# Relational graph attention over destination-sorted edges, with two layer norms

A Trainium2 kernel in Tile, and a series of changes to it. Each change is traced through the code, then its result is given.

Edges sorted by destination are processed in 196 groups of 512, with a flag that sends unsuitable inputs to a general path. A preamble builds key/value rows in `kv_d`, the query rows of the first `QB` blocks in `q_d` and index tables; the main loop then steps over k and makes the later query rows, and each group's rows are gathered on the GpSimd queue into one of `KVB` long-lived `kvs_` buffers. At step g the logits of group g are formed on the Vector engine and stored to `lg_d`; later, per block of nodes, `maxima` reads them back through `ell`, and `spread_m`, `exps` and `weigh` form the weighted values of a group at steps `at_k` - 1 and `at_k`. TensorE spreads queries and maxima over edges with the one-hot tile `hot` and projects the results, and residuals and norms follow per block. Semaphores are derived from tile accesses in program order, and pool slots pass from one tile to the next when the earlier tile's accesses are done.

## The kernel

This version passes the check below. Parts that the changes do not touch are left out, as marked.

~~~python
from contextlib import ExitStack
import concourse.bass as bass
import concourse.tile as tile
from concourse import mybir
from concourse._compat import with_exitstack
from concourse.masks import make_identity
F32 = mybir.dt.float32
BF16 = mybir.dt.bfloat16
I32 = mybir.dt.int32
AF = mybir.ActivationFunctionType
ALU = mybir.AluOpType
AX = mybir.AxisListType
PSUM = bass.MemoryType.PSUM
DRAM = bass.MemoryType.DRAM
P = 128
N = 3125
NT = 25
NP = NT * P
R = 5
HEADS = 8
HD = 16
H = 128
E = 100000
C = 782
EP = P * C
NROW = R * NP
QW = H + HEADS
KVW = 2 * H
SW = H + 2 * HEADS
J = 34
NG = C // J
LN_EPS = 1e-5
BIG = 1e30
NEG4 = -4e9
GE = 512
T = GE // P
NGR = -(-E // GE)
HG = 99
HR = NGR - HG
GP = NGR * GE
WN = 25
WR = WN * R
CATCH_UP = ()
RH = 3
D = 64
LW = HEADS + 1
PW = H + HEADS
FAR = 4000
AHEAD = 2
LAG = 8
LAG_H = 7
HALVED = 0
SR = 250
NSR = E // SR
SB = P * E // N // SR
SPAD = 5
QB = 3
KVB = 21
HELD = 21
KVA = 9
@with_exitstack
def gnn_kernel(
    ctx: ExitStack,
    tc: tile.TileContext,
    x: bass.AP,
    src: bass.AP,
    dst: bass.AP,
    edge_type: bass.AP,
    w_q: bass.AP,
    w_k: bass.AP,
    w_v: bass.AP,
    attn_bias: bass.AP,
    out_w: bass.AP,
    out_b: bass.AP,
    gamma: bass.AP,
    beta: bass.AP,
    out: bass.AP,
):
    nc = tc.nc
    flag = ctx.enter_context(tc.tile_pool(name="flag", bufs=1))
    n_bad_i = flag.tile([1, 1], I32, name="n_bad_i")
    with tc.manual_schedule():
        windowed_path(
            tc, n_bad_i, x, src, dst, edge_type, w_q, w_k, w_v, attn_bias, out_w, out_b,
            gamma, beta, out,
        )
    n_bad = nc.values_load(n_bad_i[0:1, 0:1], min_val=0, max_val=1 << 22)
    with tc.If(n_bad > 0):
        general_path(
            tc, x, src, dst, edge_type, w_q, w_k, w_v, attn_bias, out_w, out_b, gamma, beta, out
        )
def slack(n):
    n = min(n, N)
    e = E * n / N
    return int(5.0 * max(e * (1 - e / E), 0.0) ** 0.5) + 16 if 0 < n < N else 0
def full_at(n, more=0):
    last = E // N * n + slack(n) + more
    return -(-min(E, last) // GE) - 1 if n < N else NGR - 1
def block_of(g, ends=tuple(P * (b + 1) for b in range(NT))):
    return min(
        b for b, n in enumerate(ends)
        if n >= N or E // N * n - slack(n) >= min(E, (g + 1) * GE)
    )
NF = NT - 1 - HALVED
MB = [(P * b, P * (b + 1), None) for b in range(NF)]
for b in range(NF, NT):
    MB += [(n, min(n + P // 2, N), b) for n in range(P * b, min(P * (b + 1), N), P // 2)]
MEND = tuple(n for _, n, _ in MB)
NM = len(MB)
def windowed_path(
    tc, n_bad_i, x, src, dst, edge_type, w_q, w_k, w_v, attn_bias, out_w, out_b, gamma, beta, out
):
    nc = tc.nc
    ctx = ExitStack()
    const = ctx.enter_context(tc.tile_pool(name="const", bufs=1))
    dram = ctx.enter_context(tc.tile_pool(name="dram", bufs=1, space=DRAM))
    kv_d = dram.tile([((NT - 1) * P + 64) * R, KVW], F32, name="kv_d")
    q_d = dram.tile([NP * R, 3 * H], BF16, name="q_d")
    m_d = dram.tile([NP * R, 3 * HEADS], BF16, name="m_d")
    lg_d = dram.tile([GP, LW], F32, name="lg_d")
    key_d = dram.tile([NGR, GE], BF16, name="key_d")
    def keep(name, shape, dt=F32):
        return const.tile(shape, dt, name=name)
    idx = keep("idx", [P, T, NGR], I32)
    nkey = keep("nkey", [P, T, NGR])
    carried = keep("carried", [P, NGR, R])
    typ1 = keep("typ1", [P, T, NGR], BF16)
    first = keep("first", [1, NGR], I32)
    first5 = keep("first5", [1, NGR], I32)
    start_i = keep("start_i", [P, NM], I32)
    deg = keep("deg", [P, NM])
    bias_h = keep("bias_h", [P, R, HEADS // 2])
    oT = keep("oT", [P, N + WN])
    out_wT = keep("out_wT", [P, H])
    gamma_t = keep("gamma_t", [P, H])
    bias4 = keep("bias4", [P, R, HEADS])
    beta_t = keep("beta_t", [P, H])
    lift = keep("lift", [1, H])
    wq = keep("wq", [P, R, H])
    wkv = keep("wkv", [P, R, 2, H])
    kvs_ = {}
    def buffers(those):
        for i in those:
            kvs_[i] = ctx.enter_context(tc.tile_pool(name=f"kvp{i}", bufs=1)).tile(
                [P, T, KVW], F32, name=f"kv{i}"
            )
    at_once = range(KVA)
    buffers(at_once)
    ahead = ctx.enter_context(tc.tile_pool(name="ahead", bufs=3))
    pre = ExitStack()
    load = pre.enter_context(tc.tile_pool(name="load", bufs=1))
    pps = pre.enter_context(tc.tile_pool(name="pps", bufs=1, space=PSUM))
    work = pre.enter_context(tc.tile_pool(name="work", bufs=2))
    full = (NT - 1) * P
    xn = load.tile([P, NT, H], F32, name="xn")
    nc.vector.memset(xn[:, NT - 1, :], 0.0)
    nc.sync.dma_start(xn[:, :4, :], x[: 4 * P].rearrange("(i p) h -> p i h", p=P))
    fr = load.tile([1, NGR + NSR], I32, name="fr")
    with nc.allow_non_contiguous_dma(reason="one element of each group"):
        nc.sync.dma_start(
            fr[:, : NGR - 1], dst[: (NGR - 1) * GE].rearrange("(o g i) -> o g i", o=1, i=GE)[:, :, 0]
        )
        nc.sync.dma_start(
            fr[:, NGR - 1 : NGR],
            dst[(NGR - 1) * GE : (NGR - 1) * GE + 1].rearrange("(o g) -> o g", o=1),
        )
        nc.sync.dma_start(
            fr[:, NGR:], dst.rearrange("(o g i) -> o g i", o=1, i=SR)[:, :, 0]
        )
    wn = load.tile([3 * R * HEADS, H * HD], F32, name="wn")
    for s, a in enumerate((w_k, w_v, w_q)):
        nc.scalar.dma_start(
            wn[s * R * HEADS : (s + 1) * R * HEADS, :], a.rearrange("r k h d -> (r k) (h d)")
# ... lines 174 to 179 left out
    lr = load.tile([1, NGR], I32, name="lr")
    with nc.allow_non_contiguous_dma(reason="one element of each group"):
        nc.gpsimd.dma_start(
            lr[:, : NGR - 1],
            dst[: (NGR - 1) * GE].rearrange("(o g i) -> o g i", o=1, i=GE)[:, :, GE - 1],
        )
    nc.gpsimd.dma_start(lr[:, NGR - 1 :], dst[E - 1 : E].rearrange("(o g) -> o g", o=1))
    base = load.tile([HG, 2], I32, name="base")
    ident = keep("ident", [P, P])
    make_identity(nc, ident)
    def iota(name, pattern, n, base=0, mult=0, dt=F32, pool=const):
        t = pool.tile([P, n], dt, name=name)
        nc.gpsimd.iota(
            t, pattern=pattern, base=base, channel_multiplier=mult,
            allow_small_or_imprecise_dtypes=True,
        )
        return t
# ... lines 197 to 212 left out
    nextp = load.tile([P, P], F32, name="nextp")
    nc.vector.tensor_scalar(nextp, step, -1.0, None, op0=ALU.is_equal)
    wrap = load.tile([P, P], F32, name="wrap")
# ... lines 216 to 221 left out
    off = load.tile([1, NT], F32, name="off")
    cap = load.tile([P, NM], F32, name="cap")
# ... lines 224 to 227 left out
    off_h = load.tile([P, NT], F32, name="off_h")
    for b in range(NF, NT - 1):
        nc.gpsimd.memset(off_h[:, b : b + 1], float(slack(P * b + P // 2)))
    warm = load.tile([1, 1], F32, name="warm")
    nc.scalar.copy(warm, eps_t[0:1, :])
    for n in range(8):
        busy = pps.tile([P, 4, P], F32, name="busy", tag="pr", bufs=4)
# ... lines 235 to 239 left out
    for d0 in range(0, HD, 4):
        wp = pps.tile([P, 4, 3, R, HEADS], F32, name="wp", tag="wp", bufs=2)
# ... lines 242 to 249 left out
    def load_rows(name, a, pad):
        t = load.tile([HG, 2, GE], I32, name=name)
# ... lines 252 to 264 left out
    firsts = load.tile([P, (NT + 2) * SB], F32, name="firsts")
    nc.vector.memset(firsts[:, :SPAD], -1.0)
    nc.vector.memset(firsts[:, SPAD + NSR :], float(FAR))
    frf = load.tile([1, NGR + NSR], F32, name="frf")
    def begins():
        nc.vector.tensor_copy(frf, fr)
        fp = pps.tile([P, NSR], F32, name="fp", tag="tr", bufs=2)
        nc.tensor.matmul(fp, ones[0:1, :], frf[:, NGR:], start=True, stop=True)
        nc.vector.tensor_copy(firsts[:, SPAD : SPAD + NSR], fp)
    nodes = load.tile([1, NGR - 1], F32, name="nodes")
    def windows_a():
        nc.vector.tensor_copy(first, frf[:, :NGR])
        nc.vector.tensor_scalar_mul(first5, frf[:, :NGR], float(R))
        nc.vector.tensor_tensor(
            nodes, frf[:, 1:NGR], frf[:, : NGR - 1], op=ALU.subtract
        )
    def windows_b():
        fp = pps.tile([P, NGR - 1], F32, name="fp", tag="tr", bufs=2)
        nc.tensor.matmul(fp, ones[0:1, :], nodes, start=True, stop=True)
        shift = load.tile([P, NGR - 1], F32, name="shift")
# ... lines 285 to 289 left out
    grp = load.tile([P, NT], F32, name="grp")
    grp_i = load.tile([P, NT], I32, name="grp_i")
    nodeh = load.tile([P, NT], F32, name="nodeh")
    nc.vector.tensor_scalar_add(nodeh, node, -0.5)
    into = load.tile([P, NT], F32, name="into")
    live = {}
    def window(g, table, engine):
        return nc.values_load(
            table[0:1, g : g + 1],
            engines=[engine],
            min_val=0,
            max_val=(N - 1) * (R if table is first5 else 1),
            skip_runtime_bounds_check_because="destinations are nodes",
        )
    SPE, ACTE = mybir.EngineType.SP, mybir.EngineType.Activation
    def fetch_keys(g):
        kt = ahead.tile([P, T, P], BF16, name="kt")
        nc.sync.dma_start(kt.rearrange("w t p -> w (t p)"), key_d[g].partition_broadcast(P))
        live["kt", g] = kt
    def fetch_q(g):
        qw = ahead.tile([P, 3, H], BF16, name="qw")
        f = window(g, first5, SPE)
        nc.sync.dma_start(qw.rearrange("w s h -> w (s h)"), q_d[bass.ds(f, P), :])
        live["qw", g] = qw
    kept = {}
    def turn(b):
        tp = pps.tile([P, P], F32, name="tp", tag="tr", bufs=2)
        nc.tensor.transpose(tp, xn[:, b, :], ident)
        if b < QB:
            kept[b] = xT = load.tile([P, P], F32, name=f"xT{b}")
        else:
            xT = work.tile([P, P], F32, name="xT", bufs=4)
        nc.vector.tensor_copy(xT, tp)
        return xT
    def table(b, xT):
        n_ = P if b < NT - 1 else 64
        kvs = work.tile([P, R * 2, H], F32, name="kvs", bufs=3)
        wf = wkv.rearrange("h r s c -> h (r s) c")
        for n, (c0, c1) in enumerate(((0, 4), (4, 8), (8, 10))):
            pr = pps.tile([P, 4, H], F32, name="pr", tag="pr", bufs=4)
# ... lines 330 to 340 left out
    def rows_of():
        less = load.tile([P, NT, 3, SB], F32, name="less")
# ... lines 343 to 352 left out
    def in_row(b):
        dr = work.tile([P, SR], I32, name="dr", bufs=8)
        nc.gpsimd.indirect_dma_start(
            out=dr, out_offset=None, in_=dst.rearrange("(g i) -> g i", i=SR),
            in_offset=bass.IndirectOffsetOnAxis(ap=grp_i[:, b : b + 1], axis=0),
        )
        return dr
    def count(b, dr):
        sign = work.tile([P, SR], F32, name="sign")
        nc.scalar.activation(
            sign, dr, AF.Sign, bias=nodeh[:, b : b + 1], scale=-1.0,
            accum_out=into[:, b : b + 1],
        )
    kvrow = load.tile([HG, 2, GE], F32, name="kvrow")
    keyr = load.tile([HG, 2, GE], F32, name="keyr")
    typr = load.tile([HG, 2, GE], F32, name="typr")
    def keys_a():
        nc.vector.tensor_copy(base, dst_r[:, :, 0])
        basef = load.tile([HG, 2], F32, name="basef")
# ... lines 372 to 377 left out
    def keys_b():
        nc.vector.tensor_tensor(keyr, keyr, typ_r, op=ALU.add)
        keyb = load.tile([HG, 2, T, P], BF16, name="keyb")
# ... lines 381 to 386 left out
    def keys_c():
        nc.vector.scalar_tensor_tensor(
            kvrow.rearrange("g s i -> g (s i)"), src_r.rearrange("g s i -> g (s i)"), float(R),
            typ_r.rearrange("g s i -> g (s i)"), op0=ALU.mult, op1=ALU.add,
        )
        nc.scalar.activation(typr, typ_r, AF.Identity, bias=1.0)
    def along(a, s, put):
        ep = pps.tile([P, T, HG], F32, name="ep", tag="wp", bufs=2)
        for t in range(T):
            nc.tensor.transpose(ep[:, t, :], a[:, s, t::T], ident[:HG, :HG])
        n = HR if s else HG
        put(ep[:, :, :n], slice(s * HG, s * HG + n))
    def put_idx(ep, g):
        nc.vector.tensor_copy(idx[:, :, g], ep)
    def put_key(ep, g):
        nc.scalar.mul(nkey[:, :, g], ep, -1.0)
    def put_typ(ep, g):
        nc.scalar.copy(typ1[:, :, g], ep)
    def sorted_rows():
        srt = load.tile([HG, 2, GE], BF16, name="srt")
        nc.vector.tensor_tensor(
            srt[:, :, : GE - 1], dst_r[:, :, : GE - 1], dst_r[:, :, 1:], op=ALU.is_gt
        )
        nc.vector.tensor_reduce(vio[:HG, 0:1], srt[:, :, : GE - 1], AX.XY, ALU.add)
    def sorted_ends():
        lrf = load.tile([1, 2, NGR], F32, name="lrf")
# ... lines 413 to 422 left out
    begin = load.tile([P, NT + 1], F32, name="begin")
    degs = load.tile([P, NT], F32, name="degs")
    def starts():
# ... lines 426 to 431 left out
        endp = pps.tile([P, NT], F32, name="endp", tag="tr", bufs=2)
# ... lines 433 to 436 left out
    def halves():
        hp = pps.tile([P, 2, 2, NT - NF], F32, name="hp", tag="tr", bufs=2)
        for h in range(2):
            twice = load.tile([P, 2, P // 2], F32, name=f"twice{h}")
# ... lines 441 to 460 left out
    def checks():
        many = load.tile([P, NT], F32, name="many")
# ... lines 463 to 465 left out
        dev = load.tile([1, 2, NT], F32, name="dev")
# ... lines 467 to 470 left out
        if NF < NT - 1:
            half = slice(P // 2, P // 2 + 1)
            devh = load.tile([P, 2, NT - 1 - NF], F32, name="devh")
# ... lines 474 to 482 left out
        dsum = load.tile([1, 1], F32, name="dsum")
        nc.vector.tensor_reduce(dsum, dev[:, 0, :], AX.X, ALU.add)
        nc.vector.tensor_tensor(vio[0:1, 2:3], vio[0:1, 2:3], dsum, op=ALU.add)
        vp = pps.tile([P, 4], F32, name="vp", tag="tr", bufs=2)
# ... lines 487 to 489 left out
    ow = load.tile([P, H], F32, name="ow")
    def small_loads():
        nc.scalar.dma_start(beta_t, beta.partition_broadcast(P))
        nc.scalar.dma_start(gamma_t, gamma.partition_broadcast(P))
        nc.scalar.dma_start(ow, out_w)
        nc.scalar.dma_start(bias4, attn_bias.partition_broadcast(P))
        nc.scalar.dma_start(lift, out_b.rearrange("(o h) -> o h", o=1))
    def small():
# ... lines 498 to 504 left out
        op_ = pps.tile([P, P], F32, name="op_", tag="tr", bufs=2)
        nc.tensor.transpose(op_, ow, ident)
        nc.scalar.copy(out_wT, op_)
    def first_queries(b):
        q3 = work.tile([P, R, 3, H], BF16, name="q3s", bufs=QB)
        parts = []
        for c0, c1 in ((0, 3), (3, R)):
            pr = pps.tile([P, 4, H], F32, name="pr", tag="pr", bufs=4)[:, : c1 - c0, :]
            nc.tensor.matmul(pr, kept[b], wq[:, c0:c1, :], start=True, stop=True)
            nc.scalar.copy(q3[:, c0:c1, 0, :], pr)
            rem = work.tile([P, 3, H], F32, name="rem", bufs=2)[:, : c1 - c0, :]
            nc.vector.tensor_tensor(rem, pr, q3[:, c0:c1, 0, :], op=ALU.subtract)
            parts.append((q3[:, c0:c1], rem))
        for to, rem in parts:
            nc.scalar.copy(to[:, :, 1, :], rem)
            nc.vector.tensor_tensor(to[:, :, 2, :], rem, to[:, :, 1, :], op=ALU.subtract)
        nc.sync.dma_start(
            q_d[b * P * R : (b + 1) * P * R, :].rearrange("(p r) c -> p (r c)", r=R),
            q3.rearrange("p r s h -> p (r s h)"),
        )
    def no_maxima():
        nc.scalar.dma_start(
            m_d.rearrange("(p a) c -> p (a c)", p=P), oT.bitcast(BF16)[:, : NT * R * 3 * HEADS]
        )
# ... lines 529 to 547 left out
    rows, counted = {}, 0
    xT = {b: turn(b) for b in range(2)}
    for b in range(NT):
        if b + 2 < NT:
            xT[b + 2] = turn(b + 2)
        table(b, xT.pop(b))
        for f in side.get(b, ()):
            f()
        while b >= 1 and len(rows) < NT and len(rows) - counted < 8:
            rows[len(rows)] = in_row(len(rows))
        if b >= 3:
            count(counted, rows[counted])
# ... lines 560 to 563 left out
    for g in range(3):
        fetch_q(g)
    while counted < NT:
        count(counted, rows[counted])
        counted += 1
# ... lines 569 to 575 left out
    ps = ctx.enter_context(tc.tile_pool(name="ps", bufs=2, space=PSUM))
    buffers(i for i in range(KVB) if i not in at_once)
    hold = ctx.enter_context(tc.tile_pool(name="hold", bufs=HELD))
    flow = ctx.enter_context(tc.tile_pool(name="flow", bufs=2))
    late_flow = ctx.enter_context(tc.tile_pool(name="late_flow", bufs=2))
    def gather(g):
        kv = kvs_[g % KVB]
        for t in range(T):
            nc.gpsimd.indirect_dma_start(
                out=kv[:, t, :], out_offset=None, in_=kv_d[:, :],
                in_offset=bass.IndirectOffsetOnAxis(ap=idx[:, t, g : g + 1], axis=0),
            )
    def fetch_x(name, b):
        n = min(P, N - b * P)
        xb = flow.tile([P, H], F32, name=name, bufs=2 if name == "xq" else 3)
        if n < P:
            nc.vector.memset(xb, 0.0)
        nc.sync.dma_start(xb[:n], x[b * P : b * P + n, :])
        live[name, b] = xb
    def turn_q(b):
        tp = ps.tile([P, P], F32, name="tp", tag="fin", bufs=1)
        nc.tensor.transpose(tp, live.pop(("xq", b)), ident)
        live["tp"] = tp
    def turned(b):
        live["xT", b] = xT = flow.tile([P, P], F32, name="xTq", bufs=1)
        nc.scalar.copy(xT, live.pop("tp"))
        live["q3", b] = flow.tile([P, R, 3, H], BF16, name="q3", bufs=1)
    def queries(b, c0, c1):
        pr = ps.tile([P, c1 - c0, H], F32, name="prq", tag="fin", bufs=1)
        nc.tensor.matmul(pr, live["xT", b], wq[:, c0:c1, :], start=True, stop=True)
        live["pr"] = pr, live["q3", b][:, c0:c1], c1 - c0
    def first_part():
        pr, q3, n = live["pr"]
        nc.scalar.copy(q3[:, :, 0, :], pr)
    def remainder():
        pr, q3, n = live.pop("pr")
        rem = flow.tile([P, 3, H], F32, name="rem", bufs=1)
        nc.vector.tensor_tensor(rem[:, :n], pr, q3[:, :, 0, :], op=ALU.subtract)
        live["rem"] = rem[:, :n], q3
    def second_part():
        rem, q3 = live["rem"]
        nc.scalar.copy(q3[:, :, 1, :], rem)
    def third_part():
        rem, q3 = live.pop("rem")
        nc.vector.tensor_tensor(q3[:, :, 2, :], rem, q3[:, :, 1, :], op=ALU.subtract)
    def store_q(b):
        live.pop(("xT", b))
        nc.sync.dma_start(
            q_d[b * P * R : (b + 1) * P * R, :].rearrange("(p r) c -> p (r c)", r=R),
            live.pop(("q3", b)).rearrange("p r s h -> p (r s h)"),
        )
    def spot(g):
        hot = hold.tile([WR, T, P], BF16, name="hot")
        nc.vector.tensor_scalar(hot, live.pop(("kt", g))[:WR], row_of[:WR], None, op0=ALU.is_equal)
        live["hot", g] = hot
    def spread_q(g):
        hot, qw = live["hot", g], live.pop(("qw", g))
        qe = ps.tile([P, T, H], F32, name="qe")
        for t in range(T):
            for s in range(3):
                nc.tensor.matmul(
                    qe[:, t, :], hot[:, t, :], qw[:WR, s, :], start=(s == 0), stop=(s == 2)
                )
        live["qe", g] = qe
    def types(g):
        lg = hold.tile([P, T, LW], F32, name="lg")
        nc.scalar.copy(lg[:, :, HEADS], typ1[:, :, g])
        live["lg", g] = lg
    def logits(g):
        kv, lg = kvs_[g % KVB], live["lg", g]
        prod = flow.tile([P, T, H], F32, name="prod", bufs=1)
        nc.vector.tensor_tensor(prod, kv[:, :, :H], live.pop(("qe", g)), op=ALU.mult)
        nc.vector.tensor_reduce(
            lg[:, :, :HEADS], prod.rearrange("p t (k d) -> p t k d", d=HD), AX.X, ALU.add
        )
    def store_logits(g):
        nc.sync.dma_start(
            lg_d[g * GE : (g + 1) * GE, :].rearrange("(p t) c -> p (t c)", t=T),
            live["lg", g].rearrange("p t c -> p (t c)"),
        )
    def maxima_load(b):
        ell = late_flow.tile([P, D, LW], F32, name="ell", bufs=1)
        nc.gpsimd.indirect_dma_start(
            out=ell.rearrange("p s c -> p (s c)"), out_offset=None,
            in_=lg_d[: (full_at(MEND[b], D) + 1) * GE, :],
            in_offset=bass.IndirectOffsetOnAxis(ap=start_i[:, b : b + 1], axis=0),
        )
        live["ell", b] = ell
    def maxima(b, c0, c1):
        whole = MB[b][2] is None
        nh = HEADS if whole else HEADS // 2
        if c0 == 0:
            ell = live.pop(("ell", b))
            by_head = ps.tile([P, HEADS, D], F32, name="by_head", bufs=1)[:, :nh]
            if whole:
                nc.scalar.copy(by_head, ell[:, :, :HEADS].rearrange("p s k -> p k s"))
            else:
                for h in range(2):
                    at = slice(h * P // 2, (h + 1) * P // 2)
                    nc.scalar.copy(
                        by_head[at], ell[at, :, h * nh : (h + 1) * nh].rearrange("p s k -> p k s")
                    )
            mine = late_flow.tile([P, D], F32, name="mine", bufs=1)
            nc.vector.scalar_tensor_tensor(
                mine, slot, deg[:, b : b + 1], ell[:, :, HEADS], op0=ALU.is_lt, op1=ALU.mult
            )
            mx = late_flow.tile([P, R, HEADS], F32, name="mx", bufs=1)
            mx = mx.rearrange("p r k -> p (r k)")[:, : R * nh].rearrange("p (r k) -> p r k", k=nh)
            live["max", b] = by_head, mine, mx
        by_head, mine, mx = live["max", b]
        n = c1 - c0
        shut = late_flow.tile([P, R, D], F32, name="shut", bufs=1)
        for r in range(c0, c1):
            nc.vector.tensor_scalar(
                shut[:, r - c0, :], mine, float(r + 1), -BIG, op0=ALU.not_equal, op1=ALU.mult
            )
        wl = late_flow.tile([P, RH * HEADS, D], F32, name="wl", tag="wl", bufs=1)
        wl = wl[:, : n * nh].rearrange("p (r k) s -> p r k s", k=nh)
        nc.vector.tensor_tensor(
            wl,
            by_head[:, None].to_broadcast([P, n, nh, D]),
            shut[:, :n, None, :].to_broadcast([P, n, nh, D]),
            op=ALU.add,
        )
        nc.vector.tensor_reduce(mx[:, c0:c1], wl, AX.X, ALU.max)
        if c1 < R:
            return
        live.pop(("max", b))
        bias = bias4 if whole else bias_h
        nc.vector.tensor_tensor(mx, mx, bias, op=ALU.add)
        nc.vector.scalar_tensor_tensor(mx, mx, NEG4, bias, op0=ALU.max, op1=ALU.subtract)
        m3 = late_flow.tile([P, R, 2, 3, HEADS // 2], BF16, name="m3")
        if whole:
            mxs = mx.rearrange("p r (h k) -> p r h k", h=2)
        else:
            m3, mxs = m3[:, :, :1], mx[:, :, None, :]
        nc.vector.tensor_copy(m3[:, :, :, 0, :], mxs)
        nc.vector.tensor_tensor(mxs, mxs, m3[:, :, :, 0, :], op=ALU.subtract)
        nc.vector.tensor_copy(m3[:, :, :, 1, :], mxs)
        nc.vector.tensor_tensor(m3[:, :, :, 2, :], mxs, m3[:, :, :, 1, :], op=ALU.subtract)
        live["m3", b] = m3
    def store_m(b):
        n0, n1, part = MB[b]
        m3 = live.pop(("m3", b))
        to = m_d[n0 * R : (n0 + (P if part is None else P // 2)) * R, :]
        if part is None:
            nc.sync.dma_start(
                to.rearrange("(p r) c -> p (r c)", r=R), m3.rearrange("p r h s k -> p (r h s k)")
            )
        else:
            to = to.rearrange("(p r) (h c) -> h p r c", r=R, h=2)
            for h in range(2):
                nc.sync.dma_start(
                    to[h],
                    m3[h * P // 2 : (h + 1) * P // 2, :, 0].rearrange("p r s k -> p r (s k)"),
                )
    def fetch_m(g):
        mw = late_flow.tile([P, 2, 3, HEADS // 2], BF16, name="mw", bufs=4)
        f = window(g, first5, SPE)
        nc.sync.dma_start(mw.rearrange("w h s k -> w (h s k)"), m_d[bass.ds(f, P), :])
        live["mw", g] = mw
    def spread_m(g, times):
        me = ps.tile([P, T, times, 2, HEADS // 2], F32, name="me", tag="me")
        hot, mw = live.pop(("hot", g)), live.pop(("mw", g))
        for t in range(T):
            for s in range(3):
                nc.tensor.matmul(
                    me[:, t], hot[:, t, :],
                    mw[:WR, None, :, s, :].to_broadcast([WR, times, 2, HEADS // 2]),
                    start=(s == 0), stop=(s == 2),
                )
        live["mde", g] = me[:, :, 0].rearrange("p t h k -> p t (h k)")
    def less_max(g):
        mde = live["mde", g]
        nc.vector.tensor_tensor(mde, live.pop(("lg", g))[:, :, :HEADS], mde, op=ALU.subtract)
    def exps(g):
        mde = live["mde", g]
        nc.scalar.activation(mde, mde, AF.Exp, scale=0.25)
    def weigh(g):
        wv, kv = late_flow.tile([P, T, PW], F32, name="wv"), kvs_[g % KVB]
        live["wv", g] = wv
        nc.vector.tensor_tensor(
            wv[:, :, :H].rearrange("p t (k d) -> p t k d", d=HD),
            kv[:, :, H:].rearrange("p t (k d) -> p t k d", d=HD),
            live["mde", g][:, :, :, None].to_broadcast([P, T, HEADS, HD]),
            op=ALU.mult,
        )
    def weights(g):
        nc.scalar.copy(live["wv", g][:, :, H:], live.pop(("mde", g)))
    def places(g, on_dve):
        at = late_flow.tile([P, T, WR], F32, name="at", bufs=3)
        for t in range(T):
            if t < on_dve:
                nc.vector.tensor_scalar(
                    at[:, t, :], row_at[:, :WR], nkey[:, t, g : g + 1], 0.0,
                    op0=ALU.add, op1=ALU.is_equal,
                )
            else:
                nc.scalar.activation(
                    at[:, t, :], row_at[:, :WR], AF.Abs, bias=nkey[:, t, g : g + 1], scale=1.0
                )
        nc.scalar.activation(at[:, on_dve:], at[:, on_dve:], AF.Relu, bias=1.0, scale=-1.0)
        live["at", g] = at
    def sums(g, done):
        both = ps.tile([P, PW + WN], F32, name="pp")
# ... lines 781 to 795 left out
    def carry(g):
        if g < NGR - 1:
            pt = late_flow.tile([WR, PW], F32, name="pt")
            nc.scalar.copy(pt, live["pp", g])
            live["pt", g] = pt
    def norm(g):
        pp = live.pop(("pp", g))
        den = late_flow.tile([WR, HEADS], F32, name="den", bufs=1)
        nc.vector.tensor_scalar_add(den, pp[:, H:], 1e-12)
        nc.vector.reciprocal(den, den)
        o5 = late_flow.tile([WR, H], F32, name="o5")
# ... lines 807 to 813 left out
    def by_node(g):
        f = window(g, first, ACTE)
        nc.scalar.copy(oT[:, bass.ds(f, WN)], live.pop(("op", g)))
    def project(b):
        n = min(P, N - b * P)
        pj = ps.tile([P, H], F32, name="pj", tag="fin", bufs=1)
        nc.tensor.matmul(pj[:n], oT[:, b * P : b * P + n], out_wT, start=True, stop=False)
        nc.tensor.matmul(pj[:n], ones[0:1, :n], lift, start=False, stop=True)
        live["pj", b] = pj
    def pair():
        return late_flow.tile([P, 2, nc.vector.BN_AGGR_DIM], F32, name="mv", bufs=4)
    def moments(mv, h, n):
        stats = late_flow.tile([P, nc.vector.BN_STATS_DIM], F32, name="stats")
        nc.vector.bn_stats(stats[:n], h)
        nc.vector.bn_aggr(mv[:n], stats[:n])
    def residual(b):
        n = min(P, N - b * P)
        if ("mv", b) not in live:
            live["mv", b] = pair()
            nc.vector.memset(live["mv", b], 0.0)
        xb = live["xr", b]
        nc.vector.tensor_tensor(xb[:n], xb[:n], beta_t[:n], op=ALU.add)
        h = late_flow.tile([P, H], F32, name="h", bufs=3)
        nc.vector.tensor_tensor(h[:n], live.pop(("pj", b))[:n], xb[:n], op=ALU.add)
        moments(live["mv", b][:, 0, :], h[:n], n)
        live["h", b] = h
    def roots(b):
        sd = late_flow.tile([P, 2], F32, name="sd")
        nc.scalar.activation(sd, live["mv", b][:, :, 1], AF.Sqrt, bias=eps_t, scale=1.0)
        live["sd", b] = sd
    def norms(b):
        sd, mv = live.pop(("sd", b)), live.pop(("mv", b))
        nc.vector.reciprocal(sd, sd)
        if b < NT:
            n = min(P, N - b * P)
            h = live.pop(("h", b))
            nc.vector.scalar_tensor_tensor(
                h[:n], h[:n], mv[:n, 0, 0:1], gamma_t[:n], op0=ALU.subtract, op1=ALU.mult
            )
            y = late_flow.tile([P, H], F32, name="y")
            nc.vector.scalar_tensor_tensor(
                y[:n], h[:n], sd[:n, 0:1], live.pop(("xr", b))[:n], op0=ALU.mult, op1=ALU.add
            )
            if ("mv", b + 1) not in live:
                live["mv", b + 1] = pair()
                nc.vector.memset(live["mv", b + 1], 0.0)
            nxt = live["mv", b + 1]
            moments(nxt[:, 1, :], y[:n], n)
            live["y", b] = y
        if b:
            n = min(P, N - (b - 1) * P)
            z = late_flow.tile([P, H], F32, name="z")
            nc.vector.tensor_scalar(
                z[:n], live.pop(("y", b - 1))[:n], mv[:n, 1, 0:1], sd[:n, 1:2],
                op0=ALU.subtract, op1=ALU.mult,
            )
            live["z", b - 1] = z
    def store_z(b):
        n = min(P, N - b * P)
        nc.sync.dma_start(out[b * P : b * P + n, :], live.pop(("z", b))[:n, :])
    step_of, n = {}, 0
    for g in range(NGR):
        step_of[g] = n
        n += 2 if g in CATCH_UP else 1
    group_at = {k: g for g, k in step_of.items()}
    final = step_of[NGR - 1]
    def lag(b):
        return LAG if MB[b][2] is None else LAG_H
    full_step = [step_of[full_at(n, D)] for n in MEND]
    ready = [full_step[b] + lag(b) for b in range(NM)]
    at_k, k = {}, 0
    for v in range(NGR):
        k = max(k + 1, ready[block_of(v, MEND)])
        at_k[v] = k
    v_at = {k: v for v, k in at_k.items()}
    last_k = at_k[NGR - 1]
    done_at = {b: at_k[full_at(P * (b + 1))] + 4 for b in range(NT)}
    for b in range(1, NT):
        done_at[b] = max(done_at[b], done_at[b - 1] + 1)
    root_at = {b: d + 2 for b, d in done_at.items()}
    for b in range(NT):
        if final - 1 <= root_at[b] <= last_k:
            root_at[b] = max(last_k, root_at[b - 1]) + 1
    root_at[NT] = root_at[NT - 1] + 2
    norm_at = {b: r + (r < final - 1) for b, r in root_at.items()}
    q_from = []
    for b in range(NT):
        f = step_of[min(g for g in range(NGR) if min(block_of(g) + 1, NT - 1) >= b)] - 10
        while any(f <= d <= f + 2 for d in done_at.values()):
            f -= 1
        q_from.append(f)
    gathered = 0
    for gathered in range(KVA):
        gather(gathered)
    assert all(q_from[b] >= 2 for b in range(QB, NT))
    for k in range(-2, root_at[NT] + 2):
        v, g = v_at.get(k), group_at.get(k)
        q_step = {k - f: b for b, f in enumerate(q_from) if b >= QB and -2 <= k - f <= 5}
        if k >= 0 and k + 3 in group_at:
            fetch_keys(group_at[k + 3])
            fetch_q(group_at[k + 3])
# ... lines 915 to 921 left out
        if 5 in q_step:
            store_q(q_step[5])
        for u in range(NGR):
            if max(at_k[u] - 3, ready[block_of(u, MEND)] - 2) == k:
                fetch_m(u)
        for b in range(NT):
            if done_at[b] + 1 == k:
                residual(b)
        if v_at.get(k - 4) is not None:
            by_node(v_at[k - 4])
        if v_at.get(k - 2) is not None:
            carry(v_at[k - 2])
        if 1 in q_step:
# ... lines 935 to 937 left out
        if 2 in q_step or 3 in q_step:
            first_part()
        if v_at.get(k + 1) is not None:
            spread_m(v_at[k + 1], 8 if k + 1 in group_at else 12)
        if v_at.get(k - 1) is not None or v_at.get(k - 3) is not None:
            sums(v_at.get(k - 1), v_at.get(k - 3))
        if k + 1 in group_at:
            spread_q(group_at[k + 1])
        if v is not None:
            weigh(v)
        while gathered < NGR - 1 and step_of[gathered + 1] <= k + AHEAD:
            gathered += 1
            gather(gathered)
        for b in range(NM):
            if full_step[b] + 1 == k:
                maxima_load(b)
        if v_at.get(k + 1) is not None:
            less_max(v_at[k + 1])
            exps(v_at[k + 1])
        if v is not None:
            weights(v)
        if k + 1 in group_at:
            types(group_at[k + 1])
        if v_at.get(k - 2) is not None:
            norm(v_at[k - 2])
        if g is not None:
            logits(g)
            store_logits(g)
        if k + 2 in group_at:
            spot(group_at[k + 2])
        if v_at.get(k + 1) is not None:
            places(v_at[k + 1], 2 if k >= final - 1 else 0)
        if 3 in q_step or 4 in q_step:
            third_part()
        if 2 in q_step or 3 in q_step:
            remainder()
        for b in range(NM):
            whole = MB[b][2] is None
            last = ready[b] - (3 if whole else 4)
            if last - 2 == k and whole:
                maxima(b, 0, 2)
            if last - 1 == k and whole:
                maxima(b, 2, 4)
            if last == k:
                maxima(b, 4 if whole else 0, R)
                store_m(b)
# ... lines 984 to 986 left out
        for b in range(NT + 1):
            if root_at[b] == k:
                roots(b)
            if norm_at[b] == k:
                norms(b)
        if 0 in q_step:
            turn_q(q_step[0])
        if 1 in q_step:
            queries(q_step[1], 0, RH)
        if 2 in q_step:
            queries(q_step[2], RH, R)
    ctx.close()
@with_exitstack
def general_path(
    ctx: ExitStack,
    tc: tile.TileContext,
    x: bass.AP,
    src: bass.AP,
    dst: bass.AP,
    edge_type: bass.AP,
    w_q: bass.AP,
    w_k: bass.AP,
# ... lines 1009 to 1015 left out
):
    nc = tc.nc
    const = ctx.enter_context(tc.tile_pool(name="const", bufs=1))
    dram = ctx.enter_context(tc.tile_pool(name="dram", bufs=1, space=DRAM))
    ps = ctx.enter_context(tc.tile_pool(name="ps", bufs=1, space=PSUM))
    q_tab = dram.tile([NROW + 1, QW], F32, name="q_tab")
    kv_tab = dram.tile([NROW + 1, KVW], F32, name="kv_tab")
    presorted = dram.tile([EP, 2], I32, name="presorted")
    by_pair = dram.tile([EP, 2], I32, name="by_pair")
    states = dram.tile([EP + 1, SW], F32, name="states")
    edges = ctx.enter_context(tc.tile_pool(name="edges", bufs=1))
    pay = edges.tile([P, C, 2], I32, name="pay")
    pos = edges.tile([P, C], F32, name="pos")
    pos_i = edges.tile([P, C], I32, name="pos_i")
    ones_c = edges.tile([P, C], F32, name="ones_c")
    nc.vector.memset(ones_c, 1.0)
    load_ctx = ExitStack()
    load = load_ctx.enter_context(tc.tile_pool(name="load", bufs=1))
    def load_edges(name, a, pad):
        t = load.tile([P, C], I32, name=name)
# ... lines 1036 to 1045 left out
    x_t = const.tile([P, NT, H], F32, name="x_t")
# ... lines 1047 to 1050 left out
    ident = const.tile([P, P], F32, name="ident")
    make_identity(nc, ident)
    step_i = const.tile([P, P], I32, name="step_i")
    nc.gpsimd.iota(step_i, pattern=[[1, P]], base=0, channel_multiplier=-1)
    lane = const.tile([P, P], BF16, name="lane")
# ... lines 1056 to 1058 left out
    row0 = const.tile([P, 1], F32, name="row0")
# ... lines 1060 to 1066 left out
    before = const.tile([P, P], F32, name="before")
    nc.vector.tensor_scalar(before, step_i, 0.0, None, op0=ALU.is_gt)
    upto = const.tile([P, P], F32, name="upto")
    nc.vector.tensor_scalar(upto, step_i, 0.0, None, op0=ALU.is_ge)
    ones = const.tile([P, P], F32, name="ones")
    nc.vector.memset(ones, 1.0)
    zeros = const.tile([1, KVW], F32, name="zeros")
# ... lines 1074 to 1093 left out
    digit = load.tile([P, C], I32, name="digit")
    here = load.tile([P, C], F32, name="here")
    run = load.tile([P, C], F32, name="run")
    off = load.tile([P, 1], F32, name="off")
    so_far = load.tile([P, 1], F32, name="so_far")
    value = load.tile([P, 1], F32, name="value")
    def rank_by_digit(n_values):
# ... lines 1101 to 1103 left out
        with tc.For_i(0, n_values, 1):
            nc.vector.tensor_scalar(here, digit, value, None, op0=ALU.is_equal)
            nc.vector.tensor_tensor_scan(run, ones_c, here, 0.0, op0=ALU.mult, op1=ALU.add)
            both = ps.tile([P, 2], F32, name="small", tag="small", bufs=2)
# ... lines 1108 to 1123 left out
    gamma_t = const.tile([P, H], F32, name="gamma_t")
    nc.sync.dma_start(gamma_t, gamma.partition_broadcast(P))
    beta_t = const.tile([P, H], F32, name="beta_t")
    nc.sync.dma_start(beta_t, beta.partition_broadcast(P))
    out_b_t = const.tile([P, H], F32, name="out_b_t")
    nc.sync.dma_start(out_b_t, out_b.partition_broadcast(P))
    eps_t = const.tile([P, 1], F32, name="eps_t")
    nc.vector.memset(eps_t, LN_EPS)
    def transposed(in_, name):
        t = ps.tile([P, P], F32, name=name, tag="tr", bufs=2)
        nc.tensor.transpose(t, in_, ident)
        return t
    out_wT = const.tile([P, H], F32, name="out_wT")
    with tc.tile_pool(name="proj", bufs=2) as proj:
        w = proj.tile([P, 3 * R, H], F32, name="w", bufs=1)
# ... lines 1139 to 1144 left out
        bias4 = proj.tile([P, R, HEADS], F32, name="bias4", bufs=1)
        nc.scalar.dma_start(bias4, attn_bias.partition_broadcast(P))
        nc.vector.tensor_scalar_mul(bias4, bias4, 4.0)
        ow = proj.tile([P, H], F32, name="ow", bufs=1)
# ... lines 1149 to 1152 left out
        for i in range(NT):
            xT = proj.tile([P, P], F32, name="xT")
            nc.vector.tensor_copy(xT, transposed(x_t[:, i, :], "xT_ps"))
            qs = proj.tile([P, R, QW], F32, name="qs")
            kvs = proj.tile([P, R, 2, H], F32, name="kvs")
            kvf = kvs.rearrange("p r s h -> p (r s) h")
            for n, (b0, b1) in enumerate(((0, 4), (4, 7), (7, 11), (11, 15))):
                pr = ps.tile([P, 4, H], F32, name="pr", bufs=3)
# ... lines 1161 to 1173 left out
    last_i = const.tile([P, P], I32, name="last_i")
    with tc.tile_pool(name="hist", bufs=2) as hist:
        digit_i = hist.tile([P, 2, C], I32, name="digit_i", bufs=1)
        nc.vector.tensor_scalar(digit_i[:, 0, :], pay[:, :, 1], P - 1, None, op0=ALU.bitwise_and)
        nc.vector.tensor_scalar(digit_i[:, 1, :], pay[:, :, 1], 7, None, op0=ALU.arith_shift_right)
        digits = hist.tile([P, 2, C], BF16, name="digits", bufs=1)
        nc.vector.tensor_copy(digits, digit_i)
        table = ps.tile([P, P], F32, name="table", tag="acc")
        for g in range(NG):
            hot = hist.tile([P, 2, J, P], BF16, name="hot")
# ... lines 1184 to 1198 left out
        n_edges = hist.tile([P, P], F32, name="n_edges", bufs=1)
        nc.vector.tensor_copy(n_edges, table)
        ends = ps.tile([P, 2, P], F32, name="ends", tag="acc")
        nc.tensor.matmul(ends[:, 0, :], upto, n_edges, start=True, stop=True)
        nc.tensor.matmul(ends[:, 1, :], ones, n_edges, start=True, stop=True)
        first = hist.tile([P, P + 1], F32, name="first", bufs=1)
# ... lines 1205 to 1209 left out
        last = hist.tile([P, P], F32, name="last", bufs=1)
# ... lines 1211 to 1213 left out
    idx = edges.tile([P, C, 2], I32, name="idx")
    nc.sync.dma_start(idx, by_pair.rearrange("(p c) w -> p c w", c=C))
    reset = edges.tile([P, C], F32, name="reset")
# ... lines 1217 to 1219 left out
    trail = const.tile([P, SW], F32, name="trail")
    state_rows = states[:EP].rearrange("(p c) w -> p c w", c=C)
    with tc.tile_pool(name="flow", bufs=2) as flow:
        old = None
        for g in range(NG):
            j0 = g * J
            q = flow.tile([P, J, QW], F32, name="q")
            kv = flow.tile([P, J, KVW], F32, name="kv")
# ... lines 1228 to 1237 left out
            st = flow.tile([P, J, SW], F32, name="st")
# ... lines 1239 to 1242 left out
            lg = flow.tile([P, J, HEADS], F32, name="lg")
# ... lines 1244 to 1257 left out
            ex = flow.tile([P, 2, J, HEADS], F32, name="ex")
# ... lines 1259 to 1295 left out
    with tc.tile_pool(name="carry", bufs=1) as carry:
        key0 = carry.tile([P, 1], F32, name="key0")
        nc.vector.tensor_copy(key0, idx[:, 0, 1:2])
        key1 = carry.tile([P, 1], F32, name="key1")
        nc.vector.tensor_copy(key1, idx[:, C - 1, 1:2])
        same = carry.tile([P, P], F32, name="same")
# ... lines 1302 to 1309 left out
        shut = carry.tile([P, P], F32, name="shut")
# ... lines 1311 to 1314 left out
        wide = carry.tile([P, HEADS, P], F32, name="wide")
# ... lines 1316 to 1318 left out
        cm = carry.tile([P, HEADS], F32, name="cm")
        nc.vector.tensor_reduce(cm, wide, AX.X, ALU.max)
        part = carry.tile([P, HEADS, P], F32, name="part")
# ... lines 1322 to 1330 left out
        came = ps.tile([P, H + HEADS], F32, name="came", tag="acc")
# ... lines 1332 to 1336 left out
        lead = carry.tile([P, C], F32, name="lead")
        nc.vector.tensor_scalar(lead, idx[:, :, 1], key0, None, op0=ALU.is_equal)
        end = carry.tile([P, 1], F32, name="end")
        nc.vector.tensor_reduce(end, lead, AX.X, ALU.add)
        end_i = carry.tile([P, 1], I32, name="end_i")
        nc.vector.tensor_tensor(end_i, end, row0, op=ALU.add)
        got = carry.tile([P, SW], F32, name="got")
# ... lines 1344 to 1349 left out
        new = carry.tile([P, SW], F32, name="new")
        nm = new[:, H + HEADS :]
        nc.vector.tensor_tensor(nm, got[:, H + HEADS :], cm, op=ALU.max)
        f = carry.tile([P, 2, HEADS], F32, name="f")
# ... lines 1354 to 1356 left out
        add = carry.tile([P, H + HEADS], F32, name="add")
# ... lines 1358 to 1374 left out
    with tc.tile_pool(name="node", bufs=3) as node:
        def normed(y, h):
            stats = node.tile([P, nc.vector.BN_STATS_DIM], F32, name="stats")
            nc.vector.bn_stats(stats, h)
            mv = node.tile([P, nc.vector.BN_AGGR_DIM], F32, name="mv")
            nc.vector.bn_aggr(mv, stats)
            sd = node.tile([P, 1], F32, name="sd")
# ... lines 1382 to 1384 left out
        for i in range(NT):
            sg = node.tile([P, R, SW], F32, name="sg")
# ... lines 1387 to 1394 left out
            den = node.tile([P, R, HEADS], F32, name="den")
            nc.vector.tensor_scalar_add(den, sg[:, :, H : H + HEADS], 1e-12)
            nc.vector.reciprocal(den, den)
            o5 = node.tile([P, R, HEADS, HD], F32, name="o5")
# ... lines 1399 to 1405 left out
            o = node.tile([P, H], F32, name="o")
            nc.vector.tensor_reduce(o, o5.rearrange("p r k d -> p (k d) r"), AX.X, ALU.add)
            oT = node.tile([P, P], F32, name="oT")
            nc.scalar.copy(oT, transposed(o, "o_ps"))
            pj = ps.tile([P, H], F32, name="pj", tag="pr", bufs=3)
            nc.tensor.matmul(pj, oT, out_wT, start=True, stop=True)
            h = node.tile([P, H], F32, name="h")
            nc.vector.tensor_tensor(h, pj, out_b_t, op=ALU.add)
            nc.vector.tensor_tensor(h, h, x_t[:, i, :], op=ALU.add)
            y = node.tile([P, H], F32, name="y")
# ... lines 1416 to 1419 left out
            z = node.tile([P, H], F32, name="z")
# ... lines 1421 to 1423 left out
_INS = [
# ... lines 1425 to 1437 left out
def kernel(**inputs):
# ... lines 1439 to 1443 left out
    for name in _INS:
        a = np.ascontiguousarray(inputs[name])
        arrays[f"in_{name}"] = a
        args.append(
            nc.dram_tensor(f"in_{name}", a.shape, mybir.dt.from_np(a.dtype), kind="ExternalInput").ap()
        )
    args.append(nc.dram_tensor("out_0", (N, H), F32, kind="ExternalOutput").ap())
# ... lines 1451 to 1455 left out
~~~

## The check

Each version is built for the chip and then run in the instruction-level simulator with its race detector on. The run must end, and the outputs must be finite and agree with the reference within bounds. A version can fail by a data race (a PSUM bank conflict among them), a semaphore race, a deadlock, NaN or inf, wrong values, a read of memory that it has not written, or a refusal by the build. The simulator fills memory that was never written with NaN and refuses most reads of bytes that still belong to an earlier tile. Tile gives a tile its slot at its first write; tiles of one tag take their slots in the order in which the code first writes them, while other ready work may be reordered; a deadlock over slots is found when the kernel is built.

## Change 1, to the kernel above

~~~diff
--- before.py
+++ after.py
@@ -626,7 +626,8 @@
         )
     def spot(g):
         hot = hold.tile([WR, T, P], BF16, name="hot")
-        nc.vector.tensor_scalar(hot, live.pop(("kt", g))[:WR], row_of[:WR], None, op0=ALU.is_equal)
+        on = nc.vector if g < 2 else nc.gpsimd
+        on.tensor_scalar(hot, live.pop(("kt", g))[:WR], row_of[:WR], None, op0=ALU.is_equal)
         live["hot", g] = hot
     def spread_q(g):
         hot, qw = live["hot", g], live.pop(("qw", g))
~~~

For every group from 2 on, this change has `spot` compute `hot` on GpSimd, in program order with the indirect DMAs, where the Vector engine did it before. Two things are to be checked: whether each `hot` slot of `hold` is released by a `spread_m` that can run before the GpSimd queue reaches that `spot`, and whether `kt`, `row_of` and `hot` are operands GpSimd can access with the same result.

`CATCH_UP` is empty, so `step_of[g]` is g and `spot(g)` is called at step g - 2. `hold` has 21 `hot` slots, and the slot it takes was last read by `spread_m(g - 21)`, at step `at_k[g - 21] - 1`. `at_k[v]` is v + 16 for groups 0 to 6, v + 18 for 7 to 21 and v + 19 from 22 on, so that read stands at step g - 3 or before. In front of `spot(g)` on the GpSimd queue stands `gather(g)`, which waits for `weigh(g - 21)`, printed earlier in the same step or called in an earlier one. A `maxima_load` in that queue waits for an `ell` read and for logits stored in earlier steps. Every wait points backwards and no circle closes.

`kt` lies in `ahead` and `hot` in `hold`, both SBUF pools. `row_of` is read throughout the main loop, after `pre.close()` has ended `pps`, so it lies in SBUF too. The Trainium skill's page "GPSIMD Engine Reference" bars PSUM operands, and none of these is one. `is_equal` yields 0 or 1, both exact in BF16 on either engine.

Verdict: it passes the check.

Result: the version passed the check.

## Change 2, to the kernel above

~~~diff
--- before.py
+++ after.py
@@ -46,7 +46,7 @@
 LW = HEADS + 1
 PW = H + HEADS
 FAR = 4000
-AHEAD = 2
+AHEAD = 3
 LAG = 8
 LAG_H = 7
 HALVED = 0
~~~

This change raises `AHEAD` from 2 to 3, so that the main loop issues each `gather` up to three steps before its group's step, with `KVB` still 21. Two things are to be checked: whether `weigh(g - KVB)` precedes `gather(g)` in program order for every group, and whether each `maxima_load`, queued behind the earlier gathers, still delivers `ell` before its `maxima`.

With `CATCH_UP` empty, `gather(g)` is now called at step g - 3, after that step's `weigh`. Group 22 needs block 3: block 2 guarantees 12288 - 535 = 11753 edges, fewer than 23 * 512 = 11776. `full_at(512, D)` rounds 16384 + 601 + 64 = 17049 up to 34 groups, so `full_step[3]` is 33, `ready[3]` is 41 and `at_k[22]` is 41. `gather(43)` is called at step 40, and 43 % 21 = 22 % 21 = 1.

Each `kvs_` buffer is one tile made once, so no slot change protects its contents. The tracked order makes `weigh(22)` wait for the newer write, and it multiplies group 22's weights by the value rows of group 43. `at_k[v]` stays v + 19 afterwards, so every group from 22 to 174 meets the same overwrite.

`maxima_load(b)` is called at `full_step[b] + 1` and `ell` is first read at `full_step[b] + 3`, ordered by that tile; this place is intact. The sums for most destination nodes come out wrong.

Verdict: it gives wrong values.

Result: the version gave wrong values.

~~~text
output 0 (3125, 128): relative error 5.264e-01 (under 2e-2 is asked for); farthest at (2648, 52): -1.96796452999115 for 1.2516467571258545
~~~

## Change 3, to the kernel above

~~~diff
--- before.py
+++ after.py
@@ -54,9 +54,9 @@
 NSR = E // SR
 SB = P * E // N // SR
 SPAD = 5
+XG = range(3, 16, 3)
 QB = 3
-KVB = 21
-HELD = 21
+KVB = 24
 KVA = 9
 @with_exitstack
 def gnn_kernel(
@@ -138,13 +138,14 @@
     lift = keep("lift", [1, H])
     wq = keep("wq", [P, R, H])
     wkv = keep("wkv", [P, R, 2, H])
+    xi = keep("xi", [P, len(XG), T], I32)
     kvs_ = {}
     def buffers(those):
         for i in those:
             kvs_[i] = ctx.enter_context(tc.tile_pool(name=f"kvp{i}", bufs=1)).tile(
                 [P, T, KVW], F32, name=f"kv{i}"
             )
-    at_once = range(KVA)
+    at_once = [*(g for g in range(5) if g not in XG), *XG]
     buffers(at_once)
     ahead = ctx.enter_context(tc.tile_pool(name="ahead", bufs=3))
     pre = ExitStack()
@@ -155,6 +156,12 @@
     xn = load.tile([P, NT, H], F32, name="xn")
     nc.vector.memset(xn[:, NT - 1, :], 0.0)
     nc.sync.dma_start(xn[:, :4, :], x[: 4 * P].rearrange("(i p) h -> p i h", p=P))
+    nc.sync.dma_start(
+        xi,
+        src[: (NGR - 1) * GE].rearrange("(g p t) -> p g t", p=P, t=T)[
+            :, XG.start : XG.stop : XG.step, :
+        ],
+    )
     fr = load.tile([1, NGR + NSR], I32, name="fr")
     with nc.allow_non_contiguous_dma(reason="one element of each group"):
         nc.sync.dma_start(
@@ -545,6 +552,12 @@
         15: [sorted_rows],
         17: [sorted_ends],
     }
+    for i, g in enumerate(XG):
+        for t in range(T):
+            nc.gpsimd.indirect_dma_start(
+                out=kvs_[g][:, t, H:], out_offset=None, in_=x[:, :],
+                in_offset=bass.IndirectOffsetOnAxis(ap=xi[:, i, t : t + 1], axis=0),
+            )
     rows, counted = {}, 0
     xT = {b: turn(b) for b in range(2)}
     for b in range(NT):
@@ -575,10 +588,12 @@
     pre.close()
     ps = ctx.enter_context(tc.tile_pool(name="ps", bufs=2, space=PSUM))
     buffers(i for i in range(KVB) if i not in at_once)
-    hold = ctx.enter_context(tc.tile_pool(name="hold", bufs=HELD))
+    hold = ctx.enter_context(tc.tile_pool(name="hold", bufs=KVB - AHEAD))
     flow = ctx.enter_context(tc.tile_pool(name="flow", bufs=2))
     late_flow = ctx.enter_context(tc.tile_pool(name="late_flow", bufs=2))
     def gather(g):
+        if g in XG:
+            return
         kv = kvs_[g % KVB]
         for t in range(T):
             nc.gpsimd.indirect_dma_start(
~~~

This change gathers rows of `x` into the upper halves of five `kvs_` buffers early, skips `gather` for those groups, and sets `KVB` to 24 and `hold` to `KVB - AHEAD` slots. Two things are to be checked: whether the `kvs_` buffers of the `XG` groups hold key and value rows when `logits` and `weigh` read them, and whether the enlarged pools fit in SBUF.

`gather` now begins with `if g in XG:` and `return`, so groups 3, 6, 9, 12 and 15 get no rows of `kv_d`. The added loop writes `kvs_[g][:, t, H:]` for them, which is columns 128 to 255 only, and the rows come from `x`. `kvs_[3]` is allocated in its own pool before the preamble, and the next `gather` into it is group 27's, since `KVB` is 24. At step 3, `logits(3)` runs `nc.vector.tensor_tensor(prod, kv[:, :, :H], live.pop(("qe", g)), op=ALU.mult)` and reads columns 0 to 127 of that buffer, into which nothing has been put.

A second fault lies in the upper half: `weigh(3)` would take raw `x` rows as values. It is called at step `at_k[3]` = 19, so the read at step 3 is met first.

Three more buffers cost 12,288 bytes per partition and one more `hold` slot of `hot` and `lg` 1,168 before padding. The printed main-loop tiles come to about 199 KiB, against roughly 208 KiB usable by the Trainium skill's page "SBUF — State Buffer". Room does not decide; `logits(3)` reads unwritten memory.

Verdict: it reads memory that it has not written, or goes out of bounds.

Result: the version read memory that it had not written, or went out of bounds.

~~~text
RuntimeError: Attempt to read data for sbuf tensor kv3_108 (id: 29) accessed memory that's uninitialized
~~~

## Change 4, on top of change 1

~~~diff
--- before.py
+++ after.py
@@ -55,7 +55,7 @@
 SB = P * E // N // SR
 SPAD = 5
 QB = 3
-KVB = 21
+KVB = 22
 HELD = 21
 KVA = 9
 @with_exitstack
@@ -751,6 +751,7 @@
         nc.vector.tensor_tensor(mde, live.pop(("lg", g))[:, :, :HEADS], mde, op=ALU.subtract)
     def exps(g):
         mde = live["mde", g]
+        nc.vector.tensor_scalar(mde, mde, 0.0, -1e30, op0=ALU.min, op1=ALU.max)
         nc.scalar.activation(mde, mde, AF.Exp, scale=0.25)
     def weigh(g):
         wv, kv = late_flow.tile([P, T, PW], F32, name="wv"), kvs_[g % KVB]
@@ -925,6 +926,12 @@
         for u in range(NGR):
             if max(at_k[u] - 3, ready[block_of(u, MEND)] - 2) == k:
                 fetch_m(u)
+        while gathered < NGR - 1 and step_of[gathered + 1] <= k + (AHEAD if k < final - 16 else 1):
+            gathered += 1
+            gather(gathered)
+        for b in range(NM):
+            if full_step[b] + 1 == k:
+                maxima_load(b)
         for b in range(NT):
             if done_at[b] + 1 == k:
                 residual(b)
~~~

This change raises `KVB` to 22, clamps `mde` before the exponential, and adds a `gather` loop and a `maxima_load` loop after `fetch_m` while the later loops stay. Two things are to be checked: whether the single `ell` slot can pass between all the `maxima_load` calls the loops make, and whether `weigh(g - KVB)` precedes every `gather(g)` in program order.

Both `maxima_load` loops test `full_step[b] + 1 == k`, so each of the 25 blocks is loaded twice in one step, and `ell` has `bufs=1`. The second call replaces `live["ell", b]` before any `maxima` pops it. The first tile's only access is its own indirect DMA, so its slot is free once that DMA completes and the second tile can be written. The second is read only in the `c0 == 0` branch, at `full_step[b] + 3`. The smallest gap between blocks is 192 to 195: `maxima(23, 0, 2)` stands at step 195 and the next load at 196. The slot always passes.

Both `gather` loops advance the same `gathered`, so each group is gathered once, at step g - 2 in the loop's range; from step 179 on the later loop does it. `at_k[v]` is at most v + 19, so with 22 buffers `weigh(g - 22)` stands at step g - 3 or before.

The clamp acts on logits less their row's maximum, which for real edges are at most 0 up to rounding, so the weights stay.

Verdict: it passes the check.

Result: the version passed the check.

## Change 5, on top of change 1

~~~diff
--- before.py
+++ after.py
@@ -55,7 +55,7 @@
 SB = P * E // N // SR
 SPAD = 5
 QB = 3
-KVB = 21
+KVB = 22
 HELD = 21
 KVA = 9
 @with_exitstack
@@ -751,6 +751,7 @@
         nc.vector.tensor_tensor(mde, live.pop(("lg", g))[:, :, :HEADS], mde, op=ALU.subtract)
     def exps(g):
         mde = live["mde", g]
+        nc.vector.tensor_scalar(mde, mde, 0.0, -1e30, op0=ALU.min, op1=ALU.max)
         nc.scalar.activation(mde, mde, AF.Exp, scale=0.25)
     def weigh(g):
         wv, kv = late_flow.tile([P, T, PW], F32, name="wv"), kvs_[g % KVB]
@@ -925,6 +926,12 @@
         for u in range(NGR):
             if max(at_k[u] - 3, ready[block_of(u, MEND)] - 2) == k:
                 fetch_m(u)
+        while gathered < NGR - 1 and step_of[gathered + 1] <= k + (AHEAD if k < final - 16 else 1):
+            gathered += 1
+            gather(gathered)
+        for b in range(NM):
+            if full_step[b] + 1 == k:
+                maxima_load(b)
         for b in range(NT):
             if done_at[b] + 1 == k:
                 residual(b)
@@ -946,12 +953,6 @@
             spread_q(group_at[k + 1])
         if v is not None:
             weigh(v)
-        while gathered < NGR - 1 and step_of[gathered + 1] <= k + AHEAD:
-            gathered += 1
-            gather(gathered)
-        for b in range(NM):
-            if full_step[b] + 1 == k:
-                maxima_load(b)
         if v_at.get(k + 1) is not None:
             less_max(v_at[k + 1])
             exps(v_at[k + 1])
~~~

This change raises `KVB` to 22, clamps `mde` before the exponential, and moves the `gather` and `maxima_load` loops from after `weigh` to after `fetch_m`, with a shorter lead near the end. Two things are to be checked: whether `weigh(g - KVB)` precedes `gather(g)` in program order at the new place, and whether the `ell` slot is released by an earlier `maxima` before each `maxima_load`.

`final` is 195, so the moved loop calls `gather(g)` at step g - 2 up to group 180 and at step g - 1 from 181 on, now ahead of that step's `weigh`. `slack` never exceeds 806, so a block's first group is at least 8b - 2 and `ready[b]` at most 8b + 17: `at_k[v]` is at most v + 19. With 22 buffers `weigh(g - 22)` therefore stands at step g - 3 or before. For example, `weigh(22)` is at step 41 and `gather(44)`, into the same `kvs_[0]`, at step 42. `logits(g)` at step g still follows its `gather`.

`ell` has one slot, and all its reads are in the `c0 == 0` branch of `maxima`, at `full_step[b] + 3`. The next load is at `full_step[b + 1] + 1`. The closest blocks have `full_step` 192 and 195, giving a read at step 195 and a load at 196. The logits that a load needs were stored at step `full_step[b]` or before, one step earlier than the load. The clamp leaves differences between -1e30 and 0 unchanged, and a real edge's logit exceeds its row's maximum by rounding at most.

Verdict: it passes the check.

Result: the version passed the check.

## Change 6, to the kernel above

~~~diff
--- before.py
+++ after.py
@@ -46,7 +46,7 @@
 LW = HEADS + 1
 PW = H + HEADS
 FAR = 4000
-AHEAD = 2
+AHEAD = 3
 LAG = 8
 LAG_H = 7
 HALVED = 0
@@ -54,8 +54,9 @@
 NSR = E // SR
 SB = P * E // N // SR
 SPAD = 5
+XG = range(3, 16, 3)
 QB = 3
-KVB = 21
+KVB = 23
 HELD = 21
 KVA = 9
 @with_exitstack
@@ -138,13 +139,14 @@
     lift = keep("lift", [1, H])
     wq = keep("wq", [P, R, H])
     wkv = keep("wkv", [P, R, 2, H])
+    xi = keep("xi", [P, len(XG), T], I32)
     kvs_ = {}
     def buffers(those):
         for i in those:
             kvs_[i] = ctx.enter_context(tc.tile_pool(name=f"kvp{i}", bufs=1)).tile(
                 [P, T, KVW], F32, name=f"kv{i}"
             )
-    at_once = range(KVA)
+    at_once = [*(g for g in range(5) if g not in XG), *XG]
     buffers(at_once)
     ahead = ctx.enter_context(tc.tile_pool(name="ahead", bufs=3))
     pre = ExitStack()
@@ -155,6 +157,12 @@
     xn = load.tile([P, NT, H], F32, name="xn")
     nc.vector.memset(xn[:, NT - 1, :], 0.0)
     nc.sync.dma_start(xn[:, :4, :], x[: 4 * P].rearrange("(i p) h -> p i h", p=P))
+    nc.sync.dma_start(
+        xi,
+        src[: (NGR - 1) * GE].rearrange("(g p t) -> p g t", p=P, t=T)[
+            :, XG.start : XG.stop : XG.step, :
+        ],
+    )
     fr = load.tile([1, NGR + NSR], I32, name="fr")
     with nc.allow_non_contiguous_dma(reason="one element of each group"):
         nc.sync.dma_start(
@@ -579,6 +587,8 @@
     flow = ctx.enter_context(tc.tile_pool(name="flow", bufs=2))
     late_flow = ctx.enter_context(tc.tile_pool(name="late_flow", bufs=2))
     def gather(g):
+        if g in XG:
+            return
         kv = kvs_[g % KVB]
         for t in range(T):
             nc.gpsimd.indirect_dma_start(
@@ -624,6 +634,39 @@
             q_d[b * P * R : (b + 1) * P * R, :].rearrange("(p r) c -> p (r c)", r=R),
             live.pop(("q3", b)).rearrange("p r s h -> p (r s h)"),
         )
+    def fetch_types(g):
+        tr = ahead.tile([P, GE], I32, name="tr", bufs=1)
+        nc.sync.dma_start(tr, edge_type[g * GE : (g + 1) * GE].partition_broadcast(P))
+        live["tr", g] = tr
+    def turn_x(g):
+        xe = kvs_[g % KVB][:, :, H:]
+        tx = ps.tile([P, T, P], F32, name="tx", tag="me")
+        for t in range(T):
+            nc.tensor.transpose(tx[:, t, :], xe[:, t, :], ident)
+        live["tx", g] = tx
+    def by_relation(g):
+        tr, tx = live.pop(("tr", g)), live.pop(("tx", g))
+        xm = late_flow.tile([P, R, T, P], F32, name="xm", tag="wl", bufs=1)
+        for r in range(R):
+            nc.vector.scalar_tensor_tensor(
+                xm[:, r], tr.rearrange("h (p t) -> h t p", t=T), float(r), tx,
+                op0=ALU.is_equal, op1=ALU.mult,
+            )
+        live["xm", g] = xm
+    def products(g, t0):
+        xm = live["xm", g]
+        pk = ps.tile([P, 2, KVW], F32, name="pk", tag="me")
+        for t in range(2):
+            for r in range(R):
+                nc.tensor.matmul(
+                    pk[:, t, :], xm[:, r, t0 + t, :], wkv[:, r].rearrange("h s c -> h (s c)"),
+                    start=(r == 0), stop=(r == R - 1),
+                )
+        if t0:
+            live.pop(("xm", g))
+        live["pk", g, t0] = pk
+    def put_kv(g, t0):
+        nc.scalar.copy(kvs_[g % KVB][:, t0 : t0 + 2, :], live.pop(("pk", g, t0)))
     def spot(g):
         hot = hold.tile([WR, T, P], BF16, name="hot")
         nc.vector.tensor_scalar(hot, live.pop(("kt", g))[:WR], row_of[:WR], None, op0=ALU.is_equal)
@@ -896,6 +939,8 @@
             root_at[b] = max(last_k, root_at[b - 1]) + 1
     root_at[NT] = root_at[NT - 1] + 2
     norm_at = {b: r + (r < final - 1) for b, r in root_at.items()}
+    x_at = {g: step_of[g] - 5 for g in XG}
+    assert min(x_at.values()) >= -2 and max(x_at.values()) + 2 < at_k[0] - 1
     q_from = []
     for b in range(NT):
         f = step_of[min(g for g in range(NGR) if min(block_of(g) + 1, NT - 1) >= b)] - 10
@@ -906,7 +951,7 @@
     for gathered in range(KVA):
         gather(gathered)
     assert all(q_from[b] >= 2 for b in range(QB, NT))
-    for k in range(-2, root_at[NT] + 2):
+    for k in range(-4, root_at[NT] + 2):
         v, g = v_at.get(k), group_at.get(k)
         q_step = {k - f: b for b, f in enumerate(q_from) if b >= QB and -2 <= k - f <= 5}
         if k >= 0 and k + 3 in group_at:
@@ -919,11 +964,27 @@
                 fetch_x("xr", b)
             if norm_at[b + 1] + 1 == k:
                 store_z(b)
+        for b in range(NM):
+            if ready[b] - 3 == k:
+                store_m(b)
         if 5 in q_step:
             store_q(q_step[5])
         for u in range(NGR):
             if max(at_k[u] - 3, ready[block_of(u, MEND)] - 2) == k:
                 fetch_m(u)
+        for u in XG:
+            if x_at[u] - 2 == k:
+                fetch_types(u)
+        while gathered < NGR - 1 and step_of[gathered + 1] <= k + (AHEAD if k < final - 16 else 1):
+            gathered += 1
+            gather(gathered)
+        for b in range(NM):
+            if full_step[b] + 1 == k:
+                maxima_load(b)
+        for u in XG:
+            if x_at[u] + 2 == k:
+                put_kv(u, 0)
+                put_kv(u, 2)
         for b in range(NT):
             if done_at[b] + 1 == k:
                 residual(b)
@@ -945,12 +1006,6 @@
             spread_q(group_at[k + 1])
         if v is not None:
             weigh(v)
-        while gathered < NGR - 1 and step_of[gathered + 1] <= k + AHEAD:
-            gathered += 1
-            gather(gathered)
-        for b in range(NM):
-            if full_step[b] + 1 == k:
-                maxima_load(b)
         if v_at.get(k + 1) is not None:
             less_max(v_at[k + 1])
             exps(v_at[k + 1])
@@ -973,14 +1028,10 @@
             remainder()
         for b in range(NM):
             whole = MB[b][2] is None
-            last = ready[b] - (3 if whole else 4)
-            if last - 2 == k and whole:
-                maxima(b, 0, 2)
-            if last - 1 == k and whole:
-                maxima(b, 2, 4)
-            if last == k:
-                maxima(b, 4 if whole else 0, R)
-                store_m(b)
+            if ready[b] - 5 == k and whole:
+                maxima(b, 0, RH)
+            if ready[b] - 4 == k:
+                maxima(b, RH if whole else 0, R)
         for b in range(NT):
             if done_at[b] == k:
                 project(b)
@@ -989,6 +1040,13 @@
                 roots(b)
             if norm_at[b] == k:
                 norms(b)
+        for u in XG:
+            if x_at[u] == k:
+                turn_x(u)
+                by_relation(u)
+            if x_at[u] + 1 == k:
+                products(u, 0)
+                products(u, 2)
         if 0 in q_step:
             turn_q(q_step[0])
         if 1 in q_step:
~~~

This change computes keys and values of five `XG` groups on TensorE from `x` rows in `kvs_`, skips their `gather`, raises `AHEAD` and `KVB`, and reschedules gathers, `maxima` and `store_m`. Two things are to be checked: whether `kvs_[g][:, :, H:]` holds the source rows of `x` when `turn_x` reads it, and whether the `me` and `wl` slots are released before their next first write.

`gather` now returns for the groups of `XG`, and `x_at[3]` is `step_of[3] - 5`, which is -2. At that step `turn_x(3)` takes `xe = kvs_[g % KVB][:, :, H:]`, the upper half of `kvs_[3]`, and transposes its four 128-column pieces into `tx`. The diff loads source indices into `xi`, but it adds no indirect DMA that uses `xi` to bring rows of `x` into the buffer. Its one new writer, `put_kv(3, 0)` with `put_kv(3, 2)`, stands at step 0, after the transposes. The buffer was allocated before the preamble and still holds the fill, so all 512 columns of `tx` on all partitions become NaN.

`tx` and `pk` take one 2 KiB bank each of the two `me` slots; they are read by `by_relation` and `put_kv` by step 12, and `spread_m(0)` stands at step 15. The `wl` written at step 11 needs the slot of `xm` of group 15, whose `products` on TensorE do not depend on that write, so the slot passes. The slots are sound; the operand of `turn_x` is not.

Verdict: it produces NaN or inf.

Result: the version produced NaN or inf.

~~~text
NonfiniteError: tx_1206 has 65536 nan elements, 100%
~~~

## Change 7, on top of change 5

~~~diff
--- before.py
+++ after.py
@@ -626,8 +626,7 @@
         )
     def spot(g):
         hot = hold.tile([WR, T, P], BF16, name="hot")
-        on = nc.vector if g < 2 else nc.gpsimd
-        on.tensor_scalar(hot, live.pop(("kt", g))[:WR], row_of[:WR], None, op0=ALU.is_equal)
+        nc.vector.tensor_scalar(hot, live.pop(("kt", g))[:WR], row_of[:WR], None, op0=ALU.is_equal)
         live["hot", g] = hot
     def spread_q(g):
         hot, qw = live["hot", g], live.pop(("qw", g))
~~~

This change makes `spot` compute `hot` on the Vector engine for every group, where groups from 2 on had used GpSimd. Two things are to be checked: whether each `hot` slot of `hold` is released by a `spread_m` that does not depend on Vector work queued behind that `spot`, and whether every `kt` has landed before `spot` reads it and is kept until then.

`spot(g)` is called at step g - 2, and its slot among the 21 of `hold` was last read by `spread_m(g - 21)`. `at_k[v]` is at most v + 19, so that call stands at step g - 3 or before. It needs an older `hot`, an `mw` from `fetch_m` at step `at_k[v] - 2` or before, and one of two `me` slots. That slot is given back by `weigh` and `weights` of group v - 2, at `at_k[v] - 2` or before. The `store_m` feeding `mw` stands at `ready[b] - 3` or `ready[b] - 4`. All the Vector work in this chain comes before `spot(g)` in program order, so the Vector queue never waits on itself.

`fetch_keys(g)` is called at step g - 3 for groups from 3 on, one step before `spot(g)`. For the first three, `live.pop(("kt", g))` takes a tile already fetched. The read of `kt` depends on its DMA's full completion count. `ahead` has three `kt` slots, and `fetch_keys(g + 3)` takes this one at step g, after the read at g - 2. The comparison yields 0 or 1, exact in BF16.

Verdict: it passes the check.

Result: the version passed the check.
